# Max-row insertion for cross-attention through an accumulating identity matmul, the clip bound moved to Pool, and schedule shifts in the small jobs

A Trainium2 kernel in raw Bass, reviewed for correctness before it was run.

## The reference

~~~python
import numpy as np
import jax
import jax.numpy as jnp
def _softmax(x, axis=-1):
    return jax.nn.softmax(x, axis=axis)
def _gelu(x):
    return jax.nn.gelu(x, approximate=True)
def _silu(x):
    return jax.nn.silu(x)
def _sigmoid(x):
    return jax.nn.sigmoid(x)
def _layernorm(x, axis=-1, eps=1e-05):
    m = jnp.mean(x, axis=axis, keepdims=True)
    v = jnp.var(x, axis=axis, keepdims=True)
    return (x - m) / jnp.sqrt(v + eps)
def _scatter_add(tgt, idx, src, axis=0):
    return tgt.at[idx].add(src)
def _segment_sum(src, seg, n):
    return jax.ops.segment_sum(src, seg, n)
kernel_name = 'mk_perceiver_d1_seqx_r8_b17c1d'
def setup_inputs(seed: int=0):
    np.random.seed(seed)
    _w = jnp.asarray
    def _rec_inputs():
        import jax
        import jax.numpy as jnp
        _rk = jax.random.key(seed)
        x = 7.22e-05 + 1 * jax.random.normal(jax.random.fold_in(_rk, 1), (2, 128, 128), jnp.float32)
        _lenS = 128 - jax.random.randint(jax.random.fold_in(_rk, 7), (2,), 0, max(1, 128 // 4) + 1, jnp.int32)
        _lenS2 = 2048 - jax.random.randint(jax.random.fold_in(_rk, 8), (2,), 0, max(1, 2048 // 4) + 1, jnp.int32)
        _ctx_1024P = jax.random.normal(jax.random.fold_in(_rk, 11), (2, 16, 128), jnp.float32)
        _ctx_1024c = jax.random.dirichlet(jax.random.fold_in(_rk, 511), 0.3 * jnp.ones((16,), jnp.float32), (2, 2048))
        _ctx_1024t = jnp.einsum('bsk,bkd->bsd', _ctx_1024c, _ctx_1024P)
        _ctx_1024t = _ctx_1024t * jax.lax.rsqrt(jnp.mean(jnp.square(_ctx_1024t)) + 1e-12) * 0.953939
        ctx_1024 = 4.13588e-05 + 0.999923 * (_ctx_1024t + 0.3 * jax.random.normal(jax.random.fold_in(_rk, 611), (2, 2048, 128), jnp.float32))
        return (x, ctx_1024)
    x, ctx_1024 = _rec_inputs()
    def _L0_xattn_setup():
        import jax, jax.numpy as jnp
        import numpy as np
        D_MODEL = 128
        NUM_HEADS = 16
        D_K = D_MODEL // NUM_HEADS
        CLAMP = 1000000000.0
        EPS = 1e-12
        def _split_heads(x):
            b, s, _ = x.shape
            return x.reshape(b, s, NUM_HEADS, D_K).transpose(0, 2, 1, 3)
        key = jax.random.key(seed)
        ks = jax.random.split(key, 11)
        B, S, D = (4, 256, D_MODEL)
        std = 1.0 / np.sqrt(D)
        inp = {'Q': jax.random.normal(ks[0], (B, S, D), jnp.float32), 'K': jax.random.normal(ks[1], (B, S, D), jnp.float32), 'V': jax.random.normal(ks[2], (B, S, D), jnp.float32), 'Wq': jax.random.normal(ks[3], (D, D), jnp.float32) * std, 'bq': jnp.zeros((D,), jnp.float32), 'Wk': jax.random.normal(ks[4], (D, D), jnp.float32) * std, 'bk': jnp.zeros((D,), jnp.float32), 'Wv': jax.random.normal(ks[5], (D, D), jnp.float32) * std, 'bv': jnp.zeros((D,), jnp.float32), 'Wo': jax.random.normal(ks[6], (D, D), jnp.float32) * std, 'bo': jnp.zeros((D,), jnp.float32)}
        return inp
    _L0_xattn_all = _L0_xattn_setup()
    _L0_xattn_in = {k: v for k, v in _L0_xattn_all.items() if k in ('Wq', 'bq', 'Wk', 'bk', 'Wv', 'bv', 'Wo', 'bo')}
    del _L0_xattn_all
    def _L0_attn_setup():
        import jax, jax.numpy as jnp
        import numpy as np
        import math
        DIM = 128
        NUM_HEADS = 16
        HEAD_DIM = DIM // NUM_HEADS
        MAX_BIAS = 8.0
        SCALE = HEAD_DIM ** (-0.5)
        def _alibi_slopes(n):
            def pow2(n):
                start = 2.0 ** (-2.0 ** (-(math.log2(n) - 3)))
                return [start * start ** i for i in range(n)]
            if math.log2(n).is_integer():
                return pow2(n)
            c = 2 ** math.floor(math.log2(n))
            return pow2(c) + _alibi_slopes(2 * c)[0::2][:n - c]
        def _rotate_half(t):
            t1, t2 = jnp.split(t, 2, axis=-1)
            return jnp.concatenate([-t2, t1], axis=-1)
        key = jax.random.key(seed)
        k1, k2, k3, k4 = jax.random.split(key, 4)
        B, N, C = (2, 256, DIM)
        x = jax.random.normal(k1, (B, N, C), dtype=jnp.float32)
        qkv_w = jax.random.normal(k2, (3 * C, C), dtype=jnp.float32) * C ** (-0.5)
        proj_w = jax.random.normal(k3, (C, C), dtype=jnp.float32) * C ** (-0.5)
        proj_b = jax.random.normal(k4, (C,), dtype=jnp.float32) * 0.01
        slopes = jnp.asarray(np.array(_alibi_slopes(NUM_HEADS), dtype=np.float32))
        return {'x': x, 'qkv_w': qkv_w, 'proj_w': proj_w, 'proj_b': proj_b, 'slopes': slopes}
    _L0_attn_all = _L0_attn_setup()
    _L0_attn_in = {k: v for k, v in _L0_attn_all.items() if k in ('qkv_w', 'proj_w', 'proj_b', 'slopes')}
    del _L0_attn_all
    def _L0_ffn_setup():
        import jax, jax.numpy as jnp
        import numpy as np
        B, L, D = (4, 64, 128)
        E, TOP_K = (16, 4)
        F = 4 * D
        key = jax.random.key(seed)
        ks = jax.random.split(key, 6)
        scale = 0.02
        return {'x': jax.random.normal(ks[0], (B, L, D), jnp.float32), 'keys': jax.random.normal(ks[1], (E, D), jnp.float32), 'w1': jax.random.normal(ks[2], (E, F, D), jnp.float32) * scale, 'b1': jnp.zeros((E, F), jnp.float32), 'w2': jax.random.normal(ks[3], (E, D, F), jnp.float32) * scale, 'b2': jnp.zeros((E, D), jnp.float32), 'rw': jax.random.normal(ks[4], (E, D), jnp.float32) * scale, 'rb': jnp.zeros((E,), jnp.float32)}
    _L0_ffn_all = _L0_ffn_setup()
    _L0_ffn_in = {k: v for k, v in _L0_ffn_all.items() if k in ('keys', 'w1', 'b1', 'w2', 'b2', 'rw', 'rb')}
    del _L0_ffn_all
    return {'x': x, 'ctx_1024': ctx_1024, 'L0_xattn_Wq': _L0_xattn_in['Wq'], 'L0_xattn_bq': _L0_xattn_in['bq'], 'L0_xattn_Wk': _L0_xattn_in['Wk'], 'L0_xattn_bk': _L0_xattn_in['bk'], 'L0_xattn_Wv': _L0_xattn_in['Wv'], 'L0_xattn_bv': _L0_xattn_in['bv'], 'L0_xattn_Wo': _L0_xattn_in['Wo'], 'L0_xattn_bo': _L0_xattn_in['bo'], 'L0_attn_qkv_w': _L0_attn_in['qkv_w'], 'L0_attn_proj_w': _L0_attn_in['proj_w'], 'L0_attn_proj_b': _L0_attn_in['proj_b'], 'L0_attn_slopes': _L0_attn_in['slopes'], 'L0_ffn_keys': _L0_ffn_in['keys'], 'L0_ffn_w1': _L0_ffn_in['w1'], 'L0_ffn_b1': _L0_ffn_in['b1'], 'L0_ffn_w2': _L0_ffn_in['w2'], 'L0_ffn_b2': _L0_ffn_in['b2'], 'L0_ffn_rw': _L0_ffn_in['rw'], 'L0_ffn_rb': _L0_ffn_in['rb']}
def reference(x, ctx_1024, L0_xattn_Wq, L0_xattn_bq, L0_xattn_Wk, L0_xattn_bk, L0_xattn_Wv, L0_xattn_bv, L0_xattn_Wo, L0_xattn_bo, L0_attn_qkv_w, L0_attn_proj_w, L0_attn_proj_b, L0_attn_slopes, L0_ffn_keys, L0_ffn_w1, L0_ffn_b1, L0_ffn_w2, L0_ffn_b2, L0_ffn_rw, L0_ffn_rb):
    import jax
    import jax.numpy as jnp
    def _L0_xattn_ref(Q, K, V, Wq, bq, Wk, bk, Wv, bv, Wo, bo):
        import jax, jax.numpy as jnp
        import numpy as np
        D_MODEL = 128
        NUM_HEADS = 16
        D_K = D_MODEL // NUM_HEADS
        CLAMP = 1000000000.0
        EPS = 1e-12
        def _split_heads(x):
            b, s, _ = x.shape
            return x.reshape(b, s, NUM_HEADS, D_K).transpose(0, 2, 1, 3)
        Qh = _split_heads(Q @ Wq.T + bq)
        Kh = _split_heads(K @ Wk.T + bk)
        Vh = _split_heads(V @ Wv.T + bv)
        scale = jnp.sqrt(jnp.asarray(D_K, Qh.dtype))
        scores = jnp.einsum('bhqd,bhkd->bhqk', Qh, Kh) / scale
        scores = scores - jnp.max(scores, axis=-1, keepdims=True)
        scores = jnp.clip(scores, -CLAMP, CLAMP)
        attn = jax.nn.softmax(scores, axis=-1)
        attn = jnp.clip(attn, EPS, None)
        attn = attn / jnp.sum(attn, axis=-1, keepdims=True)
        ctx = jnp.einsum('bhqk,bhkd->bhqd', attn, Vh)
        b, h, s, dk = ctx.shape
        ctx = ctx.transpose(0, 2, 1, 3).reshape(b, s, D_MODEL)
        return ctx @ Wo.T + bo
    def _L0_attn_ref(x, qkv_w, proj_w, proj_b, slopes):
        import jax, jax.numpy as jnp
        import numpy as np
        import math
        DIM = 128
        NUM_HEADS = 16
        HEAD_DIM = DIM // NUM_HEADS
        MAX_BIAS = 8.0
        SCALE = HEAD_DIM ** (-0.5)
        def _alibi_slopes(n):
            def pow2(n):
                start = 2.0 ** (-2.0 ** (-(math.log2(n) - 3)))
                return [start * start ** i for i in range(n)]
            if math.log2(n).is_integer():
                return pow2(n)
            c = 2 ** math.floor(math.log2(n))
            return pow2(c) + _alibi_slopes(2 * c)[0::2][:n - c]
        def _rotate_half(t):
            t1, t2 = jnp.split(t, 2, axis=-1)
            return jnp.concatenate([-t2, t1], axis=-1)
        B, N, C = x.shape
        H, D = (NUM_HEADS, HEAD_DIM)
        qkv = (x @ qkv_w.T).reshape(B, N, 3, H, D).transpose(2, 0, 3, 1, 4)
        q, k, v = (qkv[0], qkv[1], qkv[2])
        inv_freq = 1.0 / 10000.0 ** (jnp.arange(0, D, 2, dtype=jnp.float32) / D)
        freqs = jnp.arange(N, dtype=jnp.float32)[:, None] * inv_freq[None, :]
        sin = jnp.tile(jnp.sin(freqs), (1, 2))
        cos = jnp.tile(jnp.cos(freqs), (1, 2))
        q = q * cos + _rotate_half(q) * sin
        k = k * cos + _rotate_half(k) * sin
        attn = jnp.einsum('bhqd,bhkd->bhqk', q, k) * SCALE
        pos = jnp.arange(N, dtype=jnp.float32)
        diff = pos[None, :] - pos[:, None]
        diff = jnp.where(diff > 0, 0.0, diff)
        alibi = diff[None, :, :] * slopes[:, None, None] * MAX_BIAS
        attn = attn + alibi[None]
        w = jax.nn.softmax(attn, axis=-1)
        out = jnp.einsum('bhqk,bhkd->bhqd', w, v)
        out = out.transpose(0, 2, 1, 3).reshape(B, N, C)
        return out @ proj_w.T + proj_b
    def _L0_ffn_ref(x, keys, w1, b1, w2, b2, rw, rb):
        import jax, jax.numpy as jnp
        import numpy as np
        B, L, D = (4, 64, 128)
        E, TOP_K = (16, 4)
        F = 4 * D
        diff = x[:, :, None, :] - keys
        dist2 = jnp.sum(diff * diff, axis=-1)
        logits = -dist2 + jnp.einsum('bld,ed->ble', x, rw) + rb
        topv, topi = jax.lax.top_k(logits, TOP_K)
        w = jax.nn.softmax(topv, axis=-1)
        hidden = jax.nn.gelu(jnp.einsum('bld,efd->blef', x, w1) + b1, approximate=False)
        exp_out = jnp.einsum('blef,edf->bled', hidden, w2) + b2
        sel = jnp.take_along_axis(exp_out, topi[..., None], axis=2)
        fused = jnp.sum(w[..., None] * sel, axis=2)
        return fused
    x = x + _L0_xattn_ref(_layernorm(x, axis=-1), ctx_1024, ctx_1024, L0_xattn_Wq, L0_xattn_bq, L0_xattn_Wk, L0_xattn_bk, L0_xattn_Wv, L0_xattn_bv, L0_xattn_Wo, L0_xattn_bo)
    x = x + _L0_attn_ref(_layernorm(x, axis=-1), L0_attn_qkv_w, L0_attn_proj_w, L0_attn_proj_b, L0_attn_slopes)
    x = x + _L0_ffn_ref(_layernorm(x, axis=-1), L0_ffn_keys, L0_ffn_w1, L0_ffn_b1, L0_ffn_w2, L0_ffn_b2, L0_ffn_rw, L0_ffn_rb)
    return x
_drawn_inputs = setup_inputs
def setup_inputs(seed=0):
    import zlib
    import numpy as np
    out = dict(_drawn_inputs(seed))
    spreads = {'L0_xattn_bq': (0.0, 0.294),
     'L0_xattn_bk': (0.0, 2.0),
     'L0_xattn_bv': (0.0, 0.1),
     'L0_xattn_bo': (0.0, 0.1),
     'L0_ffn_b1': (0.0, 0.43),
     'L0_ffn_b2': (0.0, 0.1),
     'L0_ffn_rb': (0.0, 2.0)}
    factors = {'L0_attn_proj_b': 6.533, 'L0_ffn_rw': 8.0}
    for name, (base, spread) in spreads.items():
        noise = np.random.default_rng([zlib.crc32(name.encode()), seed]).standard_normal(out[name].shape)
        drawn = base * np.exp(spread * noise) if base else spread * noise
        out[name] = jnp.asarray(drawn.astype(out[name].dtype))
    for name, factor in factors.items():
        out[name] = (out[name] * factor).astype(out[name].dtype)
    return out
~~~

## The kernel before

This version passed the check below.

Parts that the change does not touch are left out, as marked.

~~~python
import numpy as np
import concourse.bass as bass
from concourse import mybir
from contextlib import ExitStack
B, S, D, H = 2, 128, 128, 16
DK = D // H
CTX = 2048
E, F, TOP = 16, 512, 4
FC = F // 128
NK = CTX // 128
PAIRS = H // 2
GH = 4
NG = H // GH
HALF = 64
M_ROWS = 3
TERM0 = 3
POS = [(0, 0), (2, 0), (0, 1), (1, 0), (0, 2), (1, 1)]
N_POS = len(POS)
PICKS = [(0, 0), (0, 2), (1, 1)]
ON_CHIP = 2
Q_ROUNDS = [(0, 1), (2, 3, 6, 7), (4, 5)]
SCALE = DK ** -0.5
LN_EPS = 1e-5
CLIP = 1e-12
MAX_BIAS = 8.0
MINUS_ONES2 = 0xBF80BF80 - (1 << 32)
def build(nc, x, ctxT, wq, wk, wv, wo, bias, bo, qkvw, projw, projb, slopes,
          keysT, w1, b1, w2, b2, rwT, rb, ident_in, blocks_in, rot_in, dist_in, tri_in, quart_in, sumrow_in, pick_in, out):
    fp32, bf16, i32 = mybir.dt.float32, mybir.dt.bfloat16, mybir.dt.int32
    ALU, ACT, AX = mybir.AluOpType, mybir.ActivationFunctionType, mybir.AxisListType
    with ExitStack() as es:
        def sb(name, shape, dt=fp32):
            return es.enter_context(nc.sbuf_tensor(name, shape, dt))
        def sem(name):
            return es.enter_context(nc.semaphore(name))
        ident = sb("ident", [128, 128])
        identb = sb("identb", [128, 128], bf16)
        blocks = sb("blocks", [128, H])
        blocksb = sb("blocksb", [128, H], bf16)
# ... lines 40 to 59 left out
        kr = sb("kr", [128, 2, 1024])
        kmx = sb("kmx", [128, B * H])
        vau = sb("vau", [128, B * NK, H, DK + 1])
        qst = sb("qst", [128, PAIRS, B * S], bf16)
        qf = sb("qf", [128, B * S])
        qr = sb("qr", [128, B * S])
        qp = sb("qp", [128, 3, B * S], bf16)
        NE = 4
        ex = sb("ex", [128, NE, 512])
        mx2 = sb("mx2", [128, B, H, 4])
        mx = sb("mx", [128, B, H])
        mxr = sb("mxr", [128, GH])
        mpad = sb("mpad", [128, 2, GH // 2, 128], bf16)
        oS = sb("oS", [128, B, 512])
        oS2 = sb("oS2", [128, 512])
        x2 = sb("x2", [128, B, D])
        v2s = sb("v2s", [128, B, H, DK + 1])
        zero = sb("zero", [128, 8])
        expo = sb("expo", [128, 64])
        st = sb("st", [128, B, 6])
        mv = sb("mv", [128, B, 2])
        rstd = sb("rstd", [128, B])
        xn = sb("xn", [128, B, D])
        xT = sb("xT", [128, B * S])
        rec = sb("rec", [128, B, H])
        cn = sb("cn", [128, B, D])
        cnT = sb("cnT", [128, B * S])
        qsq = sb("qsq", [128, B * S])
        blbk = sb("blbk", [128, H])
        kmaxc = sb("kmaxc", [B * H, 1])
        count = sb("count", [128, 1])
        fk = sb("fk", [128, 2, 128], bf16)
        fq = sb("fq", [128, 2, 2, 128], bf16)
        fv = sb("fv", [128, GH, DK + 1])
        fo = sb("fo", [128, 128])
        facc = sb("facc", [128, 128])
        sm = sb("sm", [128, B, H])
# ... lines 97 to 109 left out
        wT = sb("wT", [E, B * S])
        nrm = sb("nrm", [128, B, H])
        qbk = sb("qbk", [128, B, H])
        sumq = sb("sumq", [128, B, H])
        low = sb("low", [128, B, H])
        onec = sb("onec", [128, 128])
        flag = sb("flag", [1, 1], i32)
        parts_d = nc.dram_tensor("parts_d", [B, 3, 128, CTX], bf16).ap()
# ... lines 118 to 129 left out
        ps = es.enter_context(nc.psum_tensor("ps", [128, 8, 512], fp32))
# ... lines 131 to 135 left out
        d_wt, d_w2 = ([sem(f"d_{n}{lane}") for lane in range(2)] for n in ("w1p", "w2p"))
        d_fg, d_fc, d_fs = ([sem(f"d_{n}{b}") for b in range(B)] for n in ("fg", "fc", "fs"))
        f_C, f_Cc, f_sc, f_ex, f_max, f_pv, f_add, f_end, f_clr = ([sem(f"s_f_{n}{b}") for b in range(B)] for n in (
            "C", "Cc", "sc", "ex", "max", "pv", "add", "end", "clr"))
        s = {n: sem("s_" + n) for n in (
            "dve", "pool", "init", "rstd", "xn", "xT", "xTc", "q", "q0", "qparts", "kproj", "k0", "kr", "kparts", "kpick",
            "kset", "mxd", "qpick", "qset", "kf", "kparts1", "onesD", "onesA", "bl", "qsq",
            "ksq", "ksq1", "kn", "kmx", "v", "unitA", "redA", "mpad", "mT", "mrow", "scB", "exp", "pv", "kmxT",
            "ones", "v2", "va", "nrm", "lowa", "okc", "tab", "qkv", "rope", "qkT", "qkTc", "s2", "sc2",
            "ex2", "pT", "pTd", "pv2", "lgt", "rex", "rexd", "wts", "pb", "wTp", "wTc", "up", "gelu", "acc", "down", "b2", "b2a",
            "oS", "oT", "bnd", "cnt", "flag", "cn", "cnT", "cnTc", "o")}
        block = es.enter_context(nc.Block())
        N_CONST = 16
        LEAD = 4
        N_W, N_W1 = 8, 6
        N_WARM = 5
        N_HID = 8
        N_EARLY = 10
        SMALL_AT = {34: "sums", 36: "heads", 39: "proj", 41: "normed", 43: "qkv", 45: "qkT"}
        SELF_EXP_AT = {53: [0], 54: [1], 55: [2], 57: [3]}
        def ring_jobs():
            out = []
            for u in range(8 * B * NG):
                out.append(("unit", u))
            return out + [("pair", 0), ("pair", 1)]
        JOBS = ring_jobs()
        SLOT = {job: i % 2 for i, job in enumerate(JOBS)}
        BEFORE = {job: JOBS[i - 2] for i, job in enumerate(JOBS) if i >= 2}
        N_UNITS = 8 * B * NG
        TILES = B * NG * NK // 2
        def weight_jobs():
            out = [("turn", 0)]
            for t in range(TILES):
                out += [("exp", 2 * t), ("exp", 2 * t + 1)]
                if t % 8 == 6 and t + 2 < TILES:
                    out.append(("turn", t // 8 + 1))
                if t in SMALL_AT:
                    out.append((SMALL_AT[t], 0))
            return out
        def down_jobs():
# ... lines 176 to 183 left out
        DJOBS = down_jobs()
        PAIR = [2 * SLOT["pair", i] for i in range(2)]
        SELF = 2 * [PAIR[0], PAIR[0] + 1, PAIR[1], PAIR[1] + 1, 4, 5, 6, 7]
        TAIL = 2 * [PAIR[1], 7]
        LOGITS = 2 * [PAIR[1] + 1, 6]
        DBANK = {job: PAIR[1] + i % 2 for i, job in enumerate(DJOBS)}
        DBEFORE = {job: DJOBS[i - 2] for i, job in enumerate(DJOBS) if i >= 2}
        V_BANK = [2, 3, 2, 3, 5, 6, 4, 5]
        K_BANK = [0, 1, 0, 1, 4, 5, 6, 4]
        EJOBS = weight_jobs()
        EBANK = {job: 4 + (i + 2) % 3 for i, job in enumerate(EJOBS)}
        EBEFORE = {job: EJOBS[i - 3] for i, job in enumerate(EJOBS) if i >= 3}
# ... lines 196 to 201 left out
        SUMS_B, HEADS_B, QKV_B, QK_B, NORMS_B = 4, 7, 6, 4, 5
        CLIP_SC, CLIP_PV, CLIP_C = 5, 6, 7
# ... lines 204 to 206 left out
        def clip_moves(sp, b):
            with sp.Fori(0, NG) as n:
                for r in range(2):
                    for a in range(2):
                        half = slice(HALF * a, HALF * a + HALF)
                        sp.dma_start(fq[half, r, a, :], qst[half, bass.ds(2 * n + r, 1), b * S:(b + 1) * S]
                                     .rearrange("p r n -> p (r n)")).then_inc(d_fg[b], 16)
# ... lines 214 to 224 left out
        def _(sp):
# ... lines 226 to 238 left out
            def stack(b, p):
                rows = parts_d[b].rearrange("t (g pp a d) n -> t g pp a d n", g=4, pp=2, a=2)[:, p % 4, p // 4]
                for i, (t0, t1) in enumerate(PICKS):
                    for a in range(2):
# ... lines 243 to 245 left out
                        else:
                            src = rows[t0:t1 + 1:t1 - t0, a].rearrange("t d n -> d t n")
                        sp.dma_start(kst[r0:r0 + 3 * 15 + 1:3, b, p, :], src).then_inc(d_kp[b][p], 16)
            parts_out(0)
            parts_out(1)
# ... lines 251 to 312 left out
        def _(pool):
# ... lines 314 to 318 left out
            def rstds(n, b0=0, b1=B):
                pool.wait_ge(s["rstd"], 2 * n + 1)
                pool.tensor_tensor(rstd[:, b0:b1], rstd[:, b0:b1], expo[:, b0:b1], ALU.pow).then_inc(s["rstd"], 1)
            pool.dma_start(blocks[:], blocks_in).then_inc(d_bl, 16)
            def ones(p0, p1):
                pool.memset(kst[:, 1, p0:p1, :].bitcast(i32), MINUS_ONES2).then_inc(s["ones"], 1)
            def max_terms(g):
                b, hs = g // NG, slice(GH * (g % NG), GH * (g % NG) + GH)
                pool.wait_ge(s["mxd"], g + 1)
                if g >= 2:
                    pool.wait_ge(s["mT"], g - 1)
                m = mpad[:, g % 2].rearrange("p r (a c) -> p (r a) c", a=2)
                link(pool.tensor_copy(m[:, :, 0], mx[:, b, hs]))
                link(pool.tensor_tensor(mxr[:], mx[:, b, hs], m[:, :, 0], ALU.subtract))
                link(pool.tensor_copy(m[:, :, 1], mxr[:]))
                pool.tensor_tensor(m[:, :, 2], mxr[:], m[:, :, 1], ALU.subtract).then_inc(s["mpad"], 1)
            def k_parts(n):
                b, c = n // NG, n % NG
                k3 = [kp[:, n // 2, t, 512 * (n % 2):512 * (n % 2) + 512] for t in range(3)]
                rest = kf[:, c]
                pool.wait_ge(s["kf"], c + 1)
                link(pool.tensor_copy(k3[0], rest))
                link(pool.tensor_tensor(rest, rest, k3[0], ALU.subtract))
                link(pool.tensor_copy(k3[1], rest))
                pool.tensor_tensor(k3[2], rest, k3[1], ALU.subtract).then_inc(s["kparts1"], 1)
            link(pool.memset(expo[:, 0:B], -0.5))
            pool.memset(expo[:, 4:5].bitcast(i32), MINUS_ONES2)
            pool.memset(expo[:, 8:8 + E], float(np.float32(np.e)))
            link(pool.memset(expo[:, 32:64], 0.5))
            pool.memset(vau[:, :, :, DK:DK + 1], 1.0)
            pool.memset(v2s[:, :, :, DK:DK + 1], 1.0)
            rstds(0)
            pool.memset(onec[:], 1.0)
            pool.memset(fq[:].rearrange("p r a n -> p (r a n)").bitcast(i32), 0)
            link(pool.memset(mpad[:].bitcast(i32), 0))
            pool.sem_inc(s["init"], 1)
            pool.wait_ge(d_id, 16)
            pool.tensor_copy(identb[:], ident[:]).then_inc(s["init"], 1)
            pool.wait_ge(d_bl, 16)
            pool.tensor_copy(blocksb[:], blocks[:])
            pool.wait_ge(d_cols, 16)
            pool.tensor_scalar(blbk[:], blocks[:], cols[:, 1:2], None, ALU.mult)
            pool.wait_ge(s["qparts"], 1)
            link(pool.tensor_tensor(qf[:], qr[:], qp[:, 0, :], ALU.add))
            pool.tensor_tensor(qsq[:], qf[:], qf[:], ALU.mult).then_inc(s["qsq"], 1)
            pool.wait_ge(s["kparts"], NG)
            ones(0, 3)
# ... lines 366 to 400 left out
                pool.wait_ge(s["xn"], 2 * b + 2)
                pool.tensor_tensor(xs[:, b, :], xs[:, b, :], pbB[:], ALU.add).then_inc(s["pb"], 1)
            def route_exp(b):
                pool.wait_ge(s["rex"], b + 1)
                pool.tensor_tensor(wr[:, b, :], expo[:, 8:8 + E], wr[:, b, :], ALU.pow).then_inc(s["rexd"], 1)
            rstds(1, 0, 1)
            max_terms(6)
            bias_in(0)
            max_terms(7)
            rstds(2, 0, 1)
            route_exp(0)
            rstds(3, 1, 2)
            bias_in(1)
            rstds(4, 1, 2)
            route_exp(1)
            pool.wait_ge(s["nrm"], 1)
            n32 = nrm[:].rearrange("p b h -> p (b h)")
            pool.tensor_tensor(n32, n32, expo[:, 32:64], ALU.pow).then_inc(s["nrm"], 1)
        @block.vector
        def _(dve):
            chain = [0]
            def link(ins):
                chain[0] += 1
                ins.then_inc(s["dve"], 1)
                dve.wait_ge(s["dve"], chain[0])
            def variances(bs):
                for b in bs:
                    last = dve.bn_stats(st[:, b, :], xs[:, b, :])
                link(last)
                for b in bs:
                    last = dve.bn_aggr(mv[:, b, :], st[:, b, :])
                link(last)
                b0, b1 = bs[0], bs[-1] + 1
                dve.tensor_scalar(rstd[:, b0:b1], mv[:, b0:b1, 1], LN_EPS, None, ALU.add).then_inc(s["rstd"], 1)
            def normed(n, bs):
                dve.wait_ge(s["rstd"], 2 * n + 2)
                if n > 2 * B:
# ... lines 438 to 445 left out
            def layer_norm(n):
                bs = range(B)
                variances(bs)
                normed(n, bs)
                normed_turned(n, bs, ps[:, 7, 0:B * S])
            dve.memset(kst[:, 0, ON_CHIP:4, :].bitcast(i32), MINUS_ONES2).then_inc(s["onesD"], 1)
# ... lines 452 to 474 left out
            def bound_terms(bank):
# ... lines 476 to 478 left out
                link(dve.tensor_copy(qbk[:], bnd[2]))
                dve.scalar_tensor_tensor(out=nrm[:], in0=low[:], scalar=1.02, in1=bnd[1], op0=ALU.mult, op1=ALU.mult).then_inc(s["nrm"], 1)
            def maxima(u):
                b, pair, f = unit_of(u)
# ... lines 483 to 491 left out
                if u == 7:
# ... lines 493 to 497 left out
                    link(dve.tensor_copy(m[:, :, 1], mxr[:]))
                    dve.tensor_tensor(m[:, :, 2], mxr[:], m[:, :, 1], ALU.subtract).then_inc(s["mpad"], 1)
            def normalise(b, bank):
                r = b % B
# ... lines 502 to 510 left out
            def lowest():
                dve.wait_ge(s["nrm"], 2)
                dve.wait_ge(s["mxd"], 2 * NG)
                link(dve.tensor_tensor(low[:], qbk[:], nrm[:], ALU.subtract))
                dve.tensor_tensor(low[:], low[:], mx[:], ALU.subtract).then_inc(s["lowa"], 1)
            def check():
                dve.wait_ge(s["okc"], 1)
                link(dve.scalar_tensor_tensor(out=qbk[:], in0=sumq[:], scalar=1.01 * CLIP, in1=nrm[:],
                                              op0=ALU.mult, op1=ALU.is_le))
# ... lines 520 to 554 left out
            def rotate(b, bank):
                dve.wait_ge(s["qkv"], b + 1)
                qk = ps[:, bank, 0:2 * D].rearrange("p (h a d) -> p h a d", h=2 * H, a=2)
                t, u = (rope[b][:, n].rearrange("p (h a d) -> p h a d", h=2 * H, a=2) for n in range(2))
# ... lines 559 to 566 left out
            def qk_turned(b, bank):
                dve.wait_ge(s["qkT"], b + 1)
                dve.tensor_copy(qT[:, b % B, :], ps[:, bank, 0:128])
                dve.tensor_tensor(kq[:, b % B], ps[:, bank, 128:256].unsqueeze(1).broadcast_to([128, GH, 128]),
                                  quart[:].unsqueeze(2).broadcast_to([128, GH, 128]), ALU.mult).then_inc(s["qkTc"], 1)
            def self_unit(u):
                b, hs = u // NG, slice(GH * (u % NG), GH * (u % NG) + GH)
                dve.wait_ge(s["s2"], u + 1)
                link(dve.scalar_tensor_tensor(out=sc[b][:, hs, :].rearrange("p h k -> p (h k)"), in0=ps[:, SELF[u], :], scalar=SCALE,
                                              in1=alibi[:, hs, :].rearrange("p h k -> p (h k)"), op0=ALU.mult, op1=ALU.add))
                link(dve.tensor_reduce(out=sm[:, b % B, hs], in_=sc[b][:, hs, :], axis=AX.X, op=ALU.max))
# ... lines 578 to 601 left out
            def small(kind, bank):
                if kind == "sums":
                    sums_in(0, bank)
                    normalise(0, bank)
                if kind == "heads":
                    heads_turned(0, bank)
                if kind == "proj":
                    dve.wait_ge(s["tab"], 1)
                    project_in(0, 0, ps[:, bank, 0:128])
                if kind == "normed":
                    normed_turned(1, [0], ps[:, bank, 0:128])
                if kind == "qkv":
                    rotate(0, bank)
                if kind == "qkT":
                    qk_turned(0, bank)
            for u in range(N_UNITS):
                t = u - 8 - LEAD
                if t in SMALL_AT:
                    small(SMALL_AT[t], EBANK[SMALL_AT[t], 0])
                maxima(u)
                if u == 52:
                    normed(1, [0])
            gt, eq = rankw
            def logits_in(b):
                r = b % B
                link(dve.tensor_tensor(x2[:, b % B], xn[:, b % B], xn[:, b % B], ALU.mult))
                link(dve.tensor_reduce(out=x2s[:, r:r + 1], in_=x2[:, b % B], axis=AX.X, op=ALU.add))
                dve.wait_ge(s["lgt"], b + 1)
                link(dve.tensor_scalar(lg[:, b % B], ps[:, LOGITS[b], 0:E], x2s[:, r:r + 1], None, ALU.subtract))
                link(dve.tensor_reduce(out=lmx[:, r:r + 1], in_=lg[:, b % B], axis=AX.X, op=ALU.max))
                dve.tensor_scalar(wr[:, b % B], lg[:, b % B], lmx[:, r:r + 1], None, ALU.subtract).then_inc(s["rex"], 1)
            def ranks(b):
                f_ = lg[:, b % B].unsqueeze(1).broadcast_to([128, E, E])
                e_ = lg[:, b % B].unsqueeze(2).broadcast_to([128, E, E])
                dve.tensor_tensor(gt[:, b % B], f_, e_, ALU.is_gt)
                link(dve.tensor_tensor(eq[:, b % B], f_, e_, ALU.is_equal))
                link(dve.tensor_tensor(eq[:, b % B], eq[:, b % B], tri[:], ALU.mult))
                link(dve.tensor_tensor(gt[:, b % B], gt[:, b % B], eq[:, b % B], ALU.add))
                link(dve.tensor_reduce(out=rk[:, b % B], in_=gt[:, b % B], axis=AX.X, op=ALU.add))
# ... lines 641 to 675 left out
            project_in(0, 1, ps[:, TAIL[0], 128:256])
            normed(2, [0])
            dve.wait_ge(s["pv"], TILES)
            dve.tensor_copy(oS[:, 1, :], ps[:, 7, :]).then_inc(s["oS"], 1)
# ... lines 680 to 771 left out
        def _(act):
# ... lines 773 to 777 left out
            act.wait_ge(s["pool"], 1)
            act.activation(zero[:, 0:B], expo[:, 0:B], ACT.Exp)
            act.wait_ge(s["pool"], 2)
            for p in (4, 6):
                last = act.activation(kst[:, 0, p:p + 2, :].bitcast(fp32).rearrange("p r k -> p (r k)"),
                                      expo[:, 4:5].broadcast_to([128, CTX]), ACT.Copy)
            last.then_inc(s["onesA"], 1)
            act.wait_ge(d_cols, 16)
# ... lines 786 to 800 left out
            def q_set(i):
                act.wait_ge(s["qpick"], i + 1)
                if i == 1:
                    act.activation(qst[:].rearrange("p (h g) n -> p h g n", g=4)[:, :, 2:4, :],
                                   ps[:, 6:8, :].rearrange("p g (h n) -> p h g n", h=2), ACT.Copy).then_inc(s["qset"], 1)
                else:
                    act.activation(qst[:, 2 * i:2 * i + 2, :], ps[:, 6:8, 0:B * S], ACT.Copy).then_inc(s["qset"], 1)
            def v_piece(n, bank):
                act.wait_ge(s["v"], n + 1)
                act.activation(vau[:, 4 * n:4 * n + 4, :, 0:DK], ps[:, bank, :].rearrange("p (c h d) -> p c h d", c=4, h=H),
                               ACT.Copy).then_inc(s["va"], 1)
            k_first(0)
            k_first(1)
            q_first()
            k_set(0)
            k_first(2)
            q_set(0)
            k_first(3)
            v_piece(0, V_BANK[0])
            k_set(1)
            v_piece(1, V_BANK[1])
            k_set(2)
            v_piece(2, V_BANK[2])
            k_set(3)
            v_piece(3, V_BANK[3])
            q_set(1)
            q_set(2)
            for n in range(NG):
                k_plain(NG + n)
            for n in range(NG, 2 * NG):
                v_piece(n, V_BANK[n])
            def least():
                act.wait_ge(s["lowa"], 1)
                act.activation(nrm[:], low[:], ACT.Exp, scale=SCALE).then_inc(s["okc"], 1)
            def clip_exps(b):
                with act.Fori(0, NG * NK) as it:
                    act.wait_ge(f_sc[b], it + 1)
                    act.activation(fe, ps[:, CLIP_SC, :], ACT.Exp, scale=SCALE).then_inc(f_ex[b], 1)
            def self_exp(u):
                act.wait_ge(s["sc2"], u + 1)
                b, hs = u // NG, slice(GH * (u % NG), GH * (u % NG) + GH)
                if b % B == 0:
                    act.activation(sc[b][:, hs, :], sc[b][:, hs, :], ACT.Exp).then_inc(s["ex2"], 1)
                else:
                    for h in range(GH * (u % NG), GH * (u % NG) + GH):
                        last = act.activation(sc[b][:, h, :], sc[b][:, h, :], ACT.Exp, bias=sm[:, 1, h:h + 1])
                    last.then_inc(s["ex2"], 1)
            def rows(g):
                b, r = g // NG, 2 * (g % NG)
                bank = EBANK["turn", g]
                act.wait_ge(s["mT"], g + 1)
                for a in range(2):
                    last = act.activation(
                        qst[HALF * a:HALF * a + M_ROWS, r:r + 2, b * S:(b + 1) * S],
                        ps[HALF * a:HALF * a + M_ROWS, bank, 0:128].bitcast(bf16).rearrange("p (r n) -> p r n", r=2), ACT.Copy)
                last.then_inc(s["mrow"], 1)
            def exps(t, a):
                e = 2 * t + a
                act.wait_ge(s["scB"], e + 1)
                if t >= 2:
                    act.wait_ge(s["pv"], t - 1)
                act.activation(ex[:, e % NE, :], ps[:, EBANK["exp", e], :], ACT.Exp, scale=SCALE).then_inc(s["exp"], 1)
            rows(0)
            for t in range(TILES):
                exps(t, 0)
                exps(t, 1)
                if t % 8 == 6 and t + 2 < TILES:
                    rows(t // 8 + 1)
                for u in SELF_EXP_AT.get(t, []):
                    self_exp(u)
                if t == TILES // 2:
                    act.wait_ge(s["pv"], TILES // 2)
                    act.activation(oS[:, 0, :], ps[:, 7, :], ACT.Copy).then_inc(s["oS"], 1)
            act.wait_ge(d_const, 16 * N_CONST)
            def gelu(j):
                e = j % E
                act.wait_ge(s["up"], j + 1)
                if j >= N_HID:
                    act.wait_ge(s["down"], j - N_HID + 1)
                for n in range(FC):
                    act.activation(hid[j % N_HID][:, n, :], ps[:, SELF[j % 2], 128 * n:128 * n + 128], ACT.Gelu,
                                   bias=b1s[:, FC * e + n:FC * e + n + 1]).then_inc(s["gelu"], 1)
            for j in range(N_EARLY):
                gelu(j)
            for u in range(NG, 2 * NG):
                self_exp(u)
            for j in range(N_EARLY, B * E):
                gelu(j)
                if j == 26:
                    least()
            def spread_root(n, b):
                act.wait_ge(s["rstd"], 2 * n + 1)
                act.activation(rstd[:, b:b + 1], rstd[:, b:b + 1], ACT.Sqrt).then_inc(s["rstd"], 1)
            def route_exp(b):
                act.wait_ge(s["rex"], b + 1)
                act.activation(wr[:, b % B], wr[:, b % B], ACT.Exp).then_inc(s["rexd"], 1)
            with act.If(bad_rows(act)):
                for b in range(B, 2 * B):
                    clip_exps(b % B)
                    spread_root(2 * b + 1, b % B)
                    for u in range(NG * b, NG * b + NG):
                        self_exp(u)
                    spread_root(2 * b + 2, b % B)
                    route_exp(b)
                    for j in range(E * b, E * b + E):
                        gelu(j)
        @block.tensor
        def _(pe):
            cTf = cT[:].rearrange("p b k -> p (b k)")
            def norms(bank):
# ... lines 911 to 914 left out
                for b in range(B):
                    for c in range(NK):
                        c0 = H * (NK * b + c)
                        last = pe.matmul(ps[:, bank, c0:c0 + H], ksq[b][:, c // 4, 128 * (c % 4):128 * (c % 4) + 128], blocksb[:],
                                         start=True, stop=True)
                last.then_inc(s["kn"], 1)
            def norms_turned(bank):
                pe.wait_ge(s["kmx"], 1)
                pe.transpose(ps[0:B * H, bank, 0:128], kmx[:], ident[:]).then_inc(s["kmxT"], 1)
            def bound(bank):
                pe.wait_ge(s["bnd"], 1)
                for b in range(B):
                    c0 = H * b
                    pe.matmul(ps[:, bank, c0:c0 + H], qsq[:, b * S:(b + 1) * S], blocks[:], start=True, stop=True)
                    c0 += 2 * B * H
                    pe.matmul(ps[:, bank, c0:c0 + H], qf[:, b * S:(b + 1) * S], blbk[:], start=True, stop=True)
                pe.matmul(ps[:, bank, B * H:2 * B * H], kmaxc[:].broadcast_to([B * H, 128]), ident[0:B * H, 0:B * H], start=True, stop=True)\
                    .then_inc(s["bnd"], 1)
            def keys(u):
                pe.wait_ge(d_c[[0, 1, 2, 2, 3, 3, 4, 4][u]], 16)
                if u in (2, 3):
                    pe.wait_ge(s["kr"], u - 1)
                pe.matmul(ps[:, K_BANK[u], :], wks[:], cTf[:, 512 * u:512 * u + 512], start=True, stop=True)\
                    .then_inc(s["kproj"], 1)
            def vals(n):
                bank = V_BANK[n]
                for j in range(4):
                    c = 4 * n + j
                    last = pe.matmul(ps[:, bank, 128 * j:128 * j + 128], cTf[:, 128 * c:128 * c + 128], wvs[:],
                                     start=True, stop=True)
                last.then_inc(s["v"], 1)
            def key_rows(c):
# ... lines 947 to 968 left out
            def queries():
                pe.wait_ge(s["xTc"], 1)
                pe.wait_ge(d_wq, 16)
                pe.matmul(ps[:, 7, B * S:2 * B * S], wqs[:], xT[:], start=True, stop=True).then_inc(s["q"], 1)
            def turn_first():
                pe.wait_ge(s["xn"], 1)
# ... lines 975 to 983 left out
            def bank_free(job):
                if job in EBEFORE:
                    kind, i = EBEFORE[job]
                    if kind == "exp":
                        pe.wait_ge(s["exp"], i + 1)
                    elif kind == "turn":
                        pe.wait_ge(s["mrow"], i + 1)
                    elif kind == "sums":
                        pe.wait_ge(s["cn"], 1)
                    elif kind == "heads":
                        pe.wait_ge(s["cnTc"], 1)
                    elif kind == "proj":
                        pe.wait_ge(s["rstd"], 3)
                    elif kind == "normed":
                        pe.wait_ge(s["xTc"], 2)
                    elif kind == "qkv":
                        pe.wait_ge(s["v2"], 1)
                    elif kind == "qkT":
                        pe.wait_ge(s["qkTc"], 1)
            def unit(u):
# ... lines 1004 to 1014 left out
                    pe.wait_ge(d_kp[b][pair], 16 * N_POS)
                slot_free(("unit", u))
                for a in range(2):
                    half = slice(HALF * a, HALF * a + HALF)
                    last = pe.matmul(ps[:, bank + a, :], qst[half, pair, b * S:(b + 1) * S],
                                     kst[half, b, pair, 512 * f:512 * f + 512], start=True, stop=True,
                                     tile_position=(HALF * a, 0))
                last.then_inc(s["unitA"], 1)
            def fill(n):
                pe.wait_ge(s["init"], 1)
                for _ in range(n):
                    pe.matmul(ps[:, 7, :], fq[:, 0, 0, :], kst[:, 0, ON_CHIP, 0:512], start=True, stop=True)
            def turn(g):
                pe.wait_ge(s["mpad"], g + 1)
                if g == 0:
                    pe.wait_ge(s["init"], 2)
                    pe.wait_ge(s["va"], NG + 2)
                bank_free(("turn", g))
                for r in range(2):
                    last = pe.transpose(ps[:, EBANK["turn", g], 64 * r:64 * r + 64].bitcast(bf16), mpad[:, g % 2, r, :], identb[:])
                last.then_inc(s["mT"], 1)
            def scores(t):
                g, c0 = t // 8, 2 * (t % 8)
                b, r0 = g // NG, 2 * (g % NG)
                if c0 == 0:
                    pe.wait_ge(s["mrow"], g + 1)
                if t == 0:
                    pe.wait_ge(s["va"], 2 * NG)
                bank_free(("exp", 2 * t))
                bank_free(("exp", 2 * t + 1))
                last = [None, None]
                for c in range(2):
                    for r in range(2):
                        for a in range(2):
                            half = slice(HALF * a, HALF * a + HALF)
                            col = 128 * (2 * c + r)
                            last[a] = pe.matmul(ps[:, EBANK["exp", 2 * t + a], col:col + 128],
                                                kst[half, b, r0 + r, 128 * (c0 + c):128 * (c0 + c) + 128],
                                                qst[half, r0 + r, b * S:(b + 1) * S], start=True, stop=True,
                                                tile_position=(HALF * a, 0))
                last[0].then_inc(s["scB"], 1)
                last[1].then_inc(s["scB"], 1)
            def values(t):
                g = t // 8
                b, hg = g // NG, g % NG
                pe.wait_ge(s["exp"], 2 * t + 2)
                if g % NG == 0 and t % 2 == 0:
                    pe.wait_ge(s["va"], NG * b + (t % 8) // 2 + 1)
# ... lines 1063 to 1073 left out
            for n in range(N_WARM):
                pe.matmul(ps[:, 3, :], kst[:, 0, ON_CHIP, 0:128], kst[:, 0, ON_CHIP, 0:512], start=True, stop=True)
            turn_first()
            pe.wait_ge(d_wk, 16)
# ... lines 1078 to 1127 left out
            unit(11)
            def turn_sums(sums, bank):
                for n in range(NG):
                    last = pe.transpose(ps[:, bank, 128 * n:128 * n + 128], sums[:, 128 * n:128 * n + 128], ident[:])
                return last
            def sums_out(b, bank):
                pe.wait_ge(s["oS"], 2 * b + 1)
                if b:
                    pe.wait_ge(s["exp"], 2 * TILES)
                turn_sums(oS[:, b], bank).then_inc(s["oT"], 1)
            def count_good(bank):
                pe.wait_ge(s["cnt"], 1)
                pe.matmul(ps[0:1, bank, 0:1], count[:], onec[:, 0:1], start=True, stop=True).then_inc(s["cnt"], 1)
            def clip_sums(b):
                pe.wait_ge(d_const, 16 * N_CONST)
# ... lines 1143 to 1168 left out
            def project_out(b, dst):
                pe.wait_ge(s["cnTc"], 2 * b + 1)
                pe.wait_ge(d_const, 16 * N_CONST)
                pe.matmul(dst, cnT[:, (b % B) * S:(b % B + 1) * S], wos[:], start=True, stop=True).then_inc(s["o"], 1)
            def turn_normed(b, dst):
                pe.wait_ge(s["xn"], 2 * b + 2)
                pe.transpose(dst, xn[:, b % B, :], ident[:]).then_inc(s["xT"], 1)
            def project_qkv(b, bank):
                pe.wait_ge(s["xTc"], 2 * b + 2)
                pe.matmul(ps[:, bank, 0:3 * D], xT[:, (b % B) * S:(b % B + 1) * S], qkvs[:], start=True, stop=True).then_inc(s["qkv"], 1)
            def turn_qk(b, bank):
                pe.wait_ge(s["rope"], b + 1)
                for a in range(2):
                    last = pe.transpose(ps[:, bank, 128 * a:128 * a + 128], rope[b][:, 2, 128 * a:128 * a + 128], ident[:])
                last.then_inc(s["qkT"], 1)
            def scores2(u):
                b, n = u // NG, u % NG
# ... lines 1186 to 1192 left out
                pe.matmul(ps[:, SELF[u], :], qT[r, b % B, :], kq[r, b % B].rearrange("p h k -> p (h k)"),
                          start=True, stop=True, tile_position=(32 * n, 0)).then_inc(s["s2"], 1)
            def turn_weights(u):
                pe.wait_ge(s["ex2"], u + 1)
# ... lines 1197 to 1213 left out
            def project_out2(b):
                pe.wait_ge(s["cnTc"], 2 * b + 2)
                pe.matmul(ps[:, TAIL[b], 128:256], cnT[:, (b % B) * S:(b % B + 1) * S], projs[:], start=True, stop=True).then_inc(s["o"], 1)
            def turn_normed2(b):
                pe.wait_ge(s["xn"], 2 * b + 3)
# ... lines 1219 to 1295 left out
            def logits(b):
                pe.wait_ge(s["xTc"], 2 * b + 3)
                pe.matmul(ps[:, LOGITS[b], 0:E], xT[:, (b % B) * S:(b % B + 1) * S], gk[:], start=False, stop=True).then_inc(s["lgt"], 1)
            def down_free(job):
                if job in DBEFORE:
# ... lines 1301 to 1319 left out
            def biases(b):
                pe.wait_ge(s["wTc"], b + 1)
                down_free(("b2", b))
                pe.matmul(ps[:, DBANK["b2", b], 0:D], wT[:, (b % B) * S:(b % B + 1) * S], b2s[:], start=True, stop=True).then_inc(s["b2"], 1)
            def lower(j):
                down(j)
# ... lines 1326 to 1425 left out
ROWS = np.arange(D).reshape(2, 4, 2, DK).transpose(1, 0, 2, 3).reshape(D)
# ... lines 1427 to 1435 left out
def shape_tables():
# ... lines 1437 to 1445 left out
    quart = np.tile(np.repeat(np.eye(GH, dtype=np.float32), DK, axis=0), (NG, 1))
# ... lines 1447 to 1449 left out
def kernel(**inputs):
# ... lines 1451 to 1473 left out
    for name, a in arrays.items():
        feed["in_" + name] = _np.ascontiguousarray(a)
        args.append(nc.dram_tensor("in_" + name, a.shape, _mybir.dt.from_np(a.dtype), kind="ExternalInput").ap())
    args.append(nc.dram_tensor("out_x", (B, S, D), _mybir.dt.float32, kind="ExternalOutput").ap())
# ... lines 1478 to 1480 left out
~~~

## The change

The max terms are added to the stacked queries on TensorE. An identity matmul places the group's `qst` columns in PSUM, two more matmuls add the transposed `mpad`, and ScalarE then copies both pairs back with one full-partition activation instead of two three-row copies. The clip bound's exponential moves from ScalarE to Pool as a power of `exp(SCALE)`, so ScalarE no longer has to leave its Gelu table for it, and a dummy Gelu loads that table early. The first batch's second layer norm moves one unit earlier and the query/key transpose two tiles later, to shorten stalls.

~~~diff
--- before.py
+++ after.py
@@ -74,9 +74,9 @@
         oS2 = sb("oS2", [128, 512])
         x2 = sb("x2", [128, B, D])
         v2s = sb("v2s", [128, B, H, DK + 1])
         zero = sb("zero", [128, 8])
-        expo = sb("expo", [128, 64])
+        expo = sb("expo", [128, 96])
         st = sb("st", [128, B, 6])
         mv = sb("mv", [128, B, 2])
         rstd = sb("rstd", [128, B])
         xn = sb("xn", [128, B, D])
@@ -150,9 +150,9 @@
         N_W, N_W1 = 8, 6
         N_WARM = 5
         N_HID = 8
         N_EARLY = 10
-        SMALL_AT = {34: "sums", 36: "heads", 39: "proj", 41: "normed", 43: "qkv", 45: "qkT"}
+        SMALL_AT = {34: "sums", 36: "heads", 39: "proj", 41: "normed", 43: "qkv", 47: "qkT"}
         SELF_EXP_AT = {53: [0], 54: [1], 55: [2], 57: [3]}
         def ring_jobs():
             out = []
             for u in range(8 * B * NG):
@@ -343,8 +343,9 @@
                 pool.tensor_tensor(k3[2], rest, k3[1], ALU.subtract).then_inc(s["kparts1"], 1)
             link(pool.memset(expo[:, 0:B], -0.5))
             pool.memset(expo[:, 4:5].bitcast(i32), MINUS_ONES2)
             pool.memset(expo[:, 8:8 + E], float(np.float32(np.e)))
+            pool.memset(expo[:, 64:96], float(np.float32(np.exp(SCALE))))
             link(pool.memset(expo[:, 32:64], 0.5))
             pool.memset(vau[:, :, :, DK:DK + 1], 1.0)
             pool.memset(v2s[:, :, :, DK:DK + 1], 1.0)
             rstds(0)
@@ -415,8 +416,10 @@
             route_exp(1)
             pool.wait_ge(s["nrm"], 1)
             n32 = nrm[:].rearrange("p b h -> p (b h)")
             pool.tensor_tensor(n32, n32, expo[:, 32:64], ALU.pow).then_inc(s["nrm"], 1)
+            pool.wait_ge(s["lowa"], 1)
+            pool.tensor_tensor(n32, expo[:, 64:96], low[:].rearrange("p b h -> p (b h)"), ALU.pow).then_inc(s["okc"], 1)
         @block.vector
         def _(dve):
             chain = [0]
             def link(ins):
@@ -618,9 +621,9 @@
                 t = u - 8 - LEAD
                 if t in SMALL_AT:
                     small(SMALL_AT[t], EBANK[SMALL_AT[t], 0])
                 maxima(u)
-                if u == 52:
+                if u == 51:
                     normed(1, [0])
             gt, eq = rankw
             def logits_in(b):
                 r = b % B
@@ -828,11 +831,8 @@
             for n in range(NG):
                 k_plain(NG + n)
             for n in range(NG, 2 * NG):
                 v_piece(n, V_BANK[n])
-            def least():
-                act.wait_ge(s["lowa"], 1)
-                act.activation(nrm[:], low[:], ACT.Exp, scale=SCALE).then_inc(s["okc"], 1)
             def clip_exps(b):
                 with act.Fori(0, NG * NK) as it:
                     act.wait_ge(f_sc[b], it + 1)
                     act.activation(fe, ps[:, CLIP_SC, :], ACT.Exp, scale=SCALE).then_inc(f_ex[b], 1)
@@ -848,13 +848,10 @@
             def rows(g):
                 b, r = g // NG, 2 * (g % NG)
                 bank = EBANK["turn", g]
                 act.wait_ge(s["mT"], g + 1)
-                for a in range(2):
-                    last = act.activation(
-                        qst[HALF * a:HALF * a + M_ROWS, r:r + 2, b * S:(b + 1) * S],
-                        ps[HALF * a:HALF * a + M_ROWS, bank, 0:128].bitcast(bf16).rearrange("p (r n) -> p r n", r=2), ACT.Copy)
-                last.then_inc(s["mrow"], 1)
+                act.activation(qst[:, r:r + 2, b * S:(b + 1) * S], ps[:, bank, 0:2 * S].rearrange("p (r n) -> p r n", r=2),
+                               ACT.Copy).then_inc(s["mrow"], 1)
             def exps(t, a):
                 e = 2 * t + a
                 act.wait_ge(s["scB"], e + 1)
                 if t >= 2:
@@ -870,8 +867,9 @@
                     self_exp(u)
                 if t == TILES // 2:
                     act.wait_ge(s["pv"], TILES // 2)
                     act.activation(oS[:, 0, :], ps[:, 7, :], ACT.Copy).then_inc(s["oS"], 1)
+            act.activation(zero[:, B:2 * B], zero[:, 0:B], ACT.Gelu)
             act.wait_ge(d_const, 16 * N_CONST)
             def gelu(j):
                 e = j % E
                 act.wait_ge(s["up"], j + 1)
@@ -885,10 +883,8 @@
             for u in range(NG, 2 * NG):
                 self_exp(u)
             for j in range(N_EARLY, B * E):
                 gelu(j)
-                if j == 26:
-                    least()
             def spread_root(n, b):
                 act.wait_ge(s["rstd"], 2 * n + 1)
                 act.activation(rstd[:, b:b + 1], rstd[:, b:b + 1], ACT.Sqrt).then_inc(s["rstd"], 1)
             def route_exp(b):
@@ -1029,10 +1025,12 @@
                 if g == 0:
                     pe.wait_ge(s["init"], 2)
                     pe.wait_ge(s["va"], NG + 2)
                 bank_free(("turn", g))
+                bank, b, r0 = EBANK["turn", g], g // NG, 2 * (g % NG)
+                pe.matmul(ps[:, bank, 0:2 * S], identb[:], qst[:, r0:r0 + 2, b * S:(b + 1) * S], start=True, stop=False)
                 for r in range(2):
-                    last = pe.transpose(ps[:, EBANK["turn", g], 64 * r:64 * r + 64].bitcast(bf16), mpad[:, g % 2, r, :], identb[:])
+                    last = pe.matmul(ps[:, bank, S * r:S * r + S], mpad[:, g % 2, r, :], identb[:], start=False, stop=(r == 1))
                 last.then_inc(s["mT"], 1)
             def scores(t):
                 g, c0 = t // 8, 2 * (t % 8)
                 b, r0 = g // NG, 2 * (g % NG)
~~~

## The check

The check is the build for the chip, then a run in the instruction-level simulator with its race detector on. The run must end, and the outputs must be finite and agree with the reference within bounds. The ways it can end:

A. it passes
B. a data race: two accesses to the same memory (SBUF, PSUM or DRAM) that nothing orders, a PSUM bank conflict among them
C. a semaphore race: a wait that different increments can meet, or an increment or clear that is not ordered with a wait and can change what the wait sees
D. deadlock or hang: instructions wait on each other for ever, whether the build finds the cycle, the simulator stops, or the run times out
E. NaN or inf turns up in an output or on the way
F. wrong values: finite, but they differ from the reference by more than the check allows
G. a read of memory that was never written or still holds another tile's data, or an access out of bounds
H. the build refuses the kernel: no space, an operand or instruction that the hardware rules do not allow, or a check of the builder such as low-precision accumulation
I. the chip stops the program with an error

## The review, before the run

**Max rows (`turn`, `rows`).** This is the riskiest part.
- **Values.** The first matmul computes `identb.T @ qst`, and the next two add `mpad[:, g % 2, r, :].T`. Pool zeroes all of `mpad`, and only columns 0..2 of each half are rewritten, so only rows 64a+0..2 receive a term.
- **Old content of those rows.** They must hold zero beforehand. `unit` already contracts the whole half against `kst`, whose rows 0..2 are −1, so a nonzero value would have shifted the maxima. Even such a shift would cancel in `score - max`.
- **Rounding.** Every sum is one bf16 value plus zeros in fp32, so the copy back to bf16 is exact.
- **Written-bits.** `start=True` covers columns 0:256. The two `start=False` matmuls hit 0:128 and 128:256, where the bits are set, so they accumulate. The Trainium skill's PSUM page says that `last_mm` has no effect, so on the chip `stop=(r == 1)` on half the columns is harmless.
- **Uninitialised reads.** `q_set` writes all 128 partitions of each pair, so no NaN enters the identity product.

**Order on `qst`.**
- PE's new read follows the group's own units, which already waited for the query copies.
- ScalarE overwrites after `act.wait_ge(s["mT"], g + 1)`, signalled by the last of the three matmuls.
- `scores` waits on `mrow`.
- The old write touched the same columns. Every `unit` read of those columns spans rows 0..2 too, so no new WAR pair appears.
- Other groups use another pair or another `b*S` range.

**Bank of `turn`.** The footprint grows from 128 to 256 fp32 columns. `turn(0)` lands in bank 4+(0+2)%3 = 6. The wait for `va` at `NG + 2` covers value piece 5, the last projection in bank 6. Later jobs wait for `mrow` through `bank_free`.

**Shape.** The output `ps[:, bank, 0:2 * S]` is [128, 256], while the moving operand is [128, 2, 128] with a row step that cannot be merged. The element counts agree. A builder demanding equal ranks would refuse it, and no visible matmul sets the precedent. This place deserves the least trust.

**Clip bound on Pool.**
- DVE's `lowest` reads `nrm` in a linked instruction, then increments `lowa`. Pool waits for `lowa` before overwriting `nrm`, and `check` waits for `okc`, which still has one increment.
- The new memset of `expo[:, 64:96]` precedes the linked memset of 32:64. It is therefore complete before use, and the `s["pool"]` counts of 1 and 2 that ScalarE waits for are unchanged.
- `exp(SCALE)` is about 1.424. A large negative exponent underflows to 0, as `Exp` did. Shapes are 32 against 32.
- Pool's preceding waits are the old ones, so there is no cycle.

**`qkT` at 47.**
- The jobs become exp 92, 93, turn 6, exp 94, 95, qkT, exp 96. qkT's predecessor three back is turn 6, which waits for `mrow` at 7. ScalarE does that row copy after tile 46.
- exp 98 waits for `qkTc`, which DVE gives at u = 59. DVE needs only maxima 58 before that.
- Tile 39 ("proj") has the same position modulo 8 and passed.
- The self scores use the ring banks after the 64 units, so they come later.

**`normed(1, [0])` at u = 51.** `project_in` runs at t = 39, which is u = 51, just before, and raises `rstd` to 3. Pool's `rstds(1, 0, 1)` raises it to 4. The visible `max_terms` wait pattern gives mxd 6 for group 5, which exists after u = 47. Nothing seen needs maxima 52.

**Dummy Gelu.** It reads `zero[:, 0:B]`, which ScalarE wrote at the start. The chain `mrow`, then PE, then `scB` orders the two. Columns 2:4 lie inside [128, 8].

**SBUF.** `expo` grows by 128 bytes per partition. The total is not visible and the kernel is large, so a small risk of overflow remains.

Chances: A 0.76, B 0.04, C 0.01, D 0.04, E 0.01, F 0.03, G 0.02, H 0.08, I 0.01.

Forecast: A

## The result

The version passed the check. It also gave the right result on a Trainium2 chip.

## An earlier try

An earlier version of this change failed with a data race:

~~~text
RaceCondition: Single-core race (core 0)
WRITE(expo) without proper synchronization with prior op READ(expo) which is Pool instruction #112, but this WRITE is only synchronized with Pool instructions through #111.
Prior Instruction I-744 :  PL TensorTensor wait:S[s_nrm]>=1 out=[dt.float32@nrm_set:[[32, 128], [1, 32]]] in=[dt.float32@nrm_set:[[32, 128], [1, 32]], dt.float32@expo_set+32:[[64, 128], [1, 32]]] op=AluOpType.pow  update:S[s_nrm]++1
Current Instruction I-745 :  PL Memset out=[dt.float32@expo_set+32:[[64, 128], [1, 32]]] mode=Const constant=1076754516 
~~~

From that version to this one:

~~~diff
--- before.py
+++ after.py
@@ -69,19 +69,19 @@
         mx2 = sb("mx2", [128, B, H, 4])
         mx = sb("mx", [128, B, H])
         mxr = sb("mxr", [128, GH])
         mpad = sb("mpad", [128, 2, GH // 2, 128], bf16)
         oS = sb("oS", [128, B, 512])
         oS2 = sb("oS2", [128, 512])
         x2 = sb("x2", [128, B, D])
         v2s = sb("v2s", [128, B, H, DK + 1])
         zero = sb("zero", [128, 8])
-        expo = sb("expo", [128, 64])
+        expo = sb("expo", [128, 96])
         st = sb("st", [128, B, 6])
         mv = sb("mv", [128, B, 2])
         rstd = sb("rstd", [128, B])
         xn = sb("xn", [128, B, D])
         xT = sb("xT", [128, B * S])
         rec = sb("rec", [128, B, H])
         cn = sb("cn", [128, B, D])
         cnT = sb("cnT", [128, B * S])
         qsq = sb("qsq", [128, B * S])
@@ -338,18 +338,19 @@
                 rest = kf[:, c]
                 pool.wait_ge(s["kf"], c + 1)
                 link(pool.tensor_copy(k3[0], rest))
                 link(pool.tensor_tensor(rest, rest, k3[0], ALU.subtract))
                 link(pool.tensor_copy(k3[1], rest))
                 pool.tensor_tensor(k3[2], rest, k3[1], ALU.subtract).then_inc(s["kparts1"], 1)
             link(pool.memset(expo[:, 0:B], -0.5))
             pool.memset(expo[:, 4:5].bitcast(i32), MINUS_ONES2)
             pool.memset(expo[:, 8:8 + E], float(np.float32(np.e)))
+            pool.memset(expo[:, 64:96], float(np.float32(np.exp(SCALE))))
             link(pool.memset(expo[:, 32:64], 0.5))
             pool.memset(vau[:, :, :, DK:DK + 1], 1.0)
             pool.memset(v2s[:, :, :, DK:DK + 1], 1.0)
             rstds(0)
             pool.memset(onec[:], 1.0)
             pool.memset(fq[:].rearrange("p r a n -> p (r a n)").bitcast(i32), 0)
             link(pool.memset(mpad[:].bitcast(i32), 0))
             pool.sem_inc(s["init"], 1)
             pool.wait_ge(d_id, 16)
@@ -410,21 +411,20 @@
             rstds(2, 0, 1)
             route_exp(0)
             rstds(3, 1, 2)
             bias_in(1)
             rstds(4, 1, 2)
             route_exp(1)
             pool.wait_ge(s["nrm"], 1)
             n32 = nrm[:].rearrange("p b h -> p (b h)")
             pool.tensor_tensor(n32, n32, expo[:, 32:64], ALU.pow).then_inc(s["nrm"], 1)
-            pool.memset(expo[:, 32:64], float(np.float32(np.e)))
             pool.wait_ge(s["lowa"], 1)
-            pool.tensor_tensor(n32, expo[:, 32:64], low[:].rearrange("p b h -> p (b h)"), ALU.pow).then_inc(s["okc"], 1)
+            pool.tensor_tensor(n32, expo[:, 64:96], low[:].rearrange("p b h -> p (b h)"), ALU.pow).then_inc(s["okc"], 1)
         @block.vector
         def _(dve):
             chain = [0]
             def link(ins):
                 chain[0] += 1
                 ins.then_inc(s["dve"], 1)
                 dve.wait_ge(s["dve"], chain[0])
             def variances(bs):
                 for b in bs:
@@ -509,20 +509,19 @@
                                   r4.unsqueeze(3).broadcast_to([128, NG, GH, DK]), ALU.mult).then_inc(s["cn"], 1)
             def sums_in(b, bank):
                 dve.wait_ge(s["oT"], 2 * b + 1)
                 link(dve.tensor_copy(sumq[:, b, :].rearrange("p (n g) -> p n g", n=NG),
                                      ps[:, bank, :].rearrange("p (n g c) -> p n g c", n=NG, g=GH)[:, :, :, DK]))
             def lowest():
                 dve.wait_ge(s["nrm"], 2)
                 dve.wait_ge(s["mxd"], 2 * NG)
                 link(dve.tensor_tensor(low[:], qbk[:], nrm[:], ALU.subtract))
-                link(dve.tensor_tensor(low[:], low[:], mx[:], ALU.subtract))
-                dve.tensor_scalar(low[:], low[:], SCALE, None, ALU.mult).then_inc(s["lowa"], 1)
+                dve.tensor_tensor(low[:], low[:], mx[:], ALU.subtract).then_inc(s["lowa"], 1)
             def check():
                 dve.wait_ge(s["okc"], 1)
                 link(dve.scalar_tensor_tensor(out=qbk[:], in0=sumq[:], scalar=1.01 * CLIP, in1=nrm[:],
                                               op0=ALU.mult, op1=ALU.is_le))
                 dve.tensor_reduce(out=count[:], in_=qbk[:].rearrange("p b h -> p (b h)"), axis=AX.X, op=ALU.min).then_inc(s["cnt"], 1)
             def flagged(bank):
                 dve.wait_ge(s["cnt"], 2)
                 dve.tensor_scalar(flag[:], ps[0:1, bank, 0:1], -1.0, 128.0, ALU.mult, ALU.add).then_inc(s["flag"], 1)
             def clip_sums(b):
~~~

## Which parts matter

Each of these was run through the same check:

- the change without its part at lines 419 to 622 (from `@block.vector`) of the kernel before: deadlocked ("DeadlockException: Deadlock detected! / simulate(): machine quiescent with 11 timeline(s) still parked — deadlock: /   core 0 I-1283: parked on SemWait { wait: SyncWait { sync_type: semaphore, id: 209, ant_name: Some("s_okc"), wait_mode: sem_ge_imm, wait_value: Some(1), wait_reg: None }, receive_overhead_ns: 7 }")
- the change without its part at lines 832 to 834 (from `def least():`) of the kernel before: passed the check

## Why

**The clip bound on Pool.** The earlier try reused `expo[:, 32:64]`. Pool raised `nrm` to the power held there, then at once ran a memset over the same columns. The detector refused this: the memset (I-745) overwrites what the pow (I-744, Pool instruction #112) reads, and the write "is only synchronized with Pool instructions through #111". Program order on one engine did not count as order.

The passing version gives the new base its own columns: `pool.memset(expo[:, 64:96], float(np.float32(np.exp(SCALE))))`. Nothing printed overwrites them. That memset stands before the linked memset of 32:64, so the link's wait covers it, and the number of linked instructions does not change. Moving the old memset below `pool.wait_ge(s["lowa"], 1)` would have ordered it after that read, because `lowest` waits for `nrm` at 2 before it raises `lowa`. The next pow would still have read the refilled columns with no wait after the memset, so the memset would have needed a `link` as well (not run).

The second pow overwrites `nrm`. DVE's last read of the old value in `lowest` is inside `link(...)`, before the instruction that raises `lowa`, and Pool waits for `lowa`. DVE's `check` then waits for `okc`.

**One increment, moved.** Without the part at lines 419 to 622, the simulator stopped with I-1283 parked on `s_okc` at 1. In code order, Pool's final pow would stand first and `check` with `dve.wait_ge(s["okc"], 1)` later, in the vector block. In that run the pow was absent and the ScalarE call to `least` was gone too, so nothing raised `okc`. It is a wait without an increment, not a cycle. That part also holds the move from 52 to 51, which the run does not isolate. Keeping only the definition of `least` passed: without a call it issues nothing.

**The max rows.** `identb[:]` times `qst` puts the old columns into 0:256 of the bank with `start=True`; the two `mpad` products add with `start=False` into 0:128 and 128:256. The Trainium skill's page "PSUM — Partial Sum Buffer" says a matmul adds where the written-bit is set, and the first matmul set every column used, on all 128 partitions. With `start=True` on the later ones, on the chip the queries would be replaced by the max rows (not run).

The copy back is exact if each element is one bf16 value plus zeros. That needs `mpad` zero outside columns 0..2 of each half, which its memset gives, and `qst` zero in rows 0..2 of each half beforehand, which rests partly on left-out lines.

The chain on `qst` is closed as far as it is printed: `turn` waits for `mpad`, which Pool raises after `mxd` and which DVE itself raises for group 0 at unit 7. That both follow the group's units rests partly on the left-out lines of `maxima`. In `rows`, ScalarE writes after `mT`, raised by the last of the three matmuls. `scores` waits for `mrow`.

**The shifted jobs.** At tile 46 the job list holds exp 92, exp 93 and turn 6; at tile 47 exp 94, exp 95 and `qkT`. The job three before `qkT` is turn 6, so its bank wait is `mrow` at 7. DVE copies its result out at u = 59. `normed(1, [0])` at u = 51 comes after `project_in(0, 0, ...)` in the same trip, since 51 - 8 - LEAD is 39. At u = 50 DVE would have waited for `rstd` at 4, which Pool raises after it sees the 3 that DVE would give only at u = 51 (not run).

**Not settled.** The passing run does not measure the bound itself. A bound that is too small sends the kernel to the clip path, and no run shows whether that branch was taken. The Gelu preload and the move to tile 47 were not run alone.

## On a chip

The version also gave the right result on a Trainium2 chip. That speaks for those inputs, and it does not show how tight the bound was or whether the clip path was taken. A simulator pass alone would leave open how the chip's Pool `pow` rounds, on which nothing is shown. It would also leave open the written-bits, which the Trainium skill's PSUM page describes as kept per quadrant and column; here the first matmul covers all 128 partitions, so that coarser grain changes nothing.

## The review in hindsight

The forecast was right. The deciding steps were the count of one `okc` increment on Pool, the order of `nrm` through `lowa`, and the chain from `mpad` through `mT` and `mrow` to `scores`. The run without the Pool part confirms that `check` hangs on that single increment.

The treatment of `expo` was sound. It says the new memset is "complete before use", which is the read-after-write side. The danger that failed the earlier try was the other side: overwriting columns that the previous Pool instruction still reads. The separate columns 64:96 remove it, and the review does not say so.

One argument is too loose: "Even such a shift would cancel in `score - max`". Were rows 0..2 of `qst` nonzero, the fp32 sum with a max term would be rounded to bf16 in the copy back, so the shift would cancel only approximately. Zero rows are what keep the step exact.

The rank difference between the [128, 256] output and the [128, 2, 128] moving operand was named the place of least trust. The builder accepted it. Stating that doubt openly, with a modest chance on H, was reasonable.

## What to carry to other kernels

When a constant table is refilled for a second use, look for the instruction that last read it, even on the same engine: the earlier try raced with two neighbouring Pool instructions. Look also for the wait between the refill and its next reader. Fresh columns, filled once at the start under an existing wait, avoid the overwrite. When work moves between engines, find what now raises each semaphore that the work used to raise; the run without the Pool part hung on exactly that. When an accumulating matmul replaces a partial overwrite, check that the first matmul covers every column and partition that the later ones add to.
